# A change to a kernel

A Trainium2 kernel in raw Bass. Each change is traced through the code before it is run; then its result is given, and at the end why.

## The inputs

From the reference program:

~~~python
kernel_name = 'mk_seq_preln_d1_jaxref_r8_47c918'
_drawn_inputs = setup_inputs
def setup_inputs(seed: int=0):
    np.random.seed(seed)
    _w = jnp.asarray
    def _L0_attn_setup():
        import jax, jax.numpy as jnp
        import numpy as np
        import math
        N_HEADS = 16
        def rotate_half(x):
            x1 = x[..., :x.shape[-1] // 2]
            x2 = x[..., x.shape[-1] // 2:]
            return jnp.concatenate([-x2, x1], axis=-1)
        key = jax.random.key(seed)
        ks = jax.random.split(key, 3)
        B, S, D = (2, 256, 256)
        x = jax.random.normal(ks[0], (B, S, D), dtype=jnp.float32)
        w_qkv = jax.random.normal(ks[1], (D, 3 * D), dtype=jnp.float32) * (1.0 / math.sqrt(D))
        b_qkv = jnp.zeros((3 * D,), dtype=jnp.float32)
        w_o = jax.random.normal(ks[2], (D, D), dtype=jnp.float32) * (1.0 / math.sqrt(D))
        b_o = jnp.zeros((D,), dtype=jnp.float32)
        return {'x': x, 'w_qkv': w_qkv, 'b_qkv': b_qkv, 'w_o': w_o, 'b_o': b_o}
    _L0_attn_in = _L0_attn_setup()
    def _L0_ffn_setup():
        import jax, jax.numpy as jnp
        import numpy as np
        B, S, D_IN, D_OUT = (4, 256, 256, 256)
        EPS = 1e-10
        key = jax.random.key(seed)
        kx, kw, kb = jax.random.split(key, 3)
        x = jax.random.normal(kx, (B, S, D_IN), dtype=jnp.float32)
        weight = jax.random.normal(kw, (D_OUT, D_IN), dtype=jnp.float32) * 0.02
        bias = jax.random.normal(kb, (D_OUT,), dtype=jnp.float32) * 0.02
        return {'x': x, 'weight': weight, 'bias': bias}
    _L0_ffn_in = _L0_ffn_setup()
    _d = {'L0_attn_x': _L0_attn_in['x'], 'L0_attn_w_qkv': _L0_attn_in['w_qkv'], 'L0_attn_b_qkv': _L0_attn_in['b_qkv'], 'L0_attn_w_o': _L0_attn_in['w_o'], 'L0_attn_b_o': _L0_attn_in['b_o'], 'L0_ffn_weight': _L0_ffn_in['weight'], 'L0_ffn_bias': _L0_ffn_in['bias']}
    _x0 = _d['L0_attn_x']
    _d['L0_attn_x'] = jax.random.normal(jax.random.fold_in(jax.random.key(seed), 1), (8, 256, 256), dtype=_x0.dtype)
    del _x0
    return _d
def setup_inputs(seed=0):
    import zlib
    import numpy as np
    out = dict(_drawn_inputs(seed))
    spreads = {'L0_attn_b_qkv': (0.0, 0.1), 'L0_attn_b_o': (0.0, 0.1)}
    factors = {'L0_ffn_bias': 2.938}
    for name, (base, spread) in spreads.items():
        noise = np.random.default_rng([zlib.crc32(name.encode()), seed]).standard_normal(out[name].shape)
        drawn = base * np.exp(spread * noise) if base else spread * noise
        out[name] = jnp.asarray(drawn.astype(out[name].dtype))
    for name, factor in factors.items():
        out[name] = (out[name] * factor).astype(out[name].dtype)
    return out
~~~

## The kernel

This version passes the check below. Parts that the changes do not touch are left out, as marked.

~~~python
from contextlib import ExitStack
import numpy as np
import concourse.bass as bass
from concourse import mybir
F32 = mybir.dt.float32
F32R = mybir.dt.float32r
BF16 = mybir.dt.bfloat16
ALU = mybir.AluOpType
ACT = mybir.ActivationFunctionType
AX = mybir.AxisListType
P = 128
B, S, D = 8, 256, 256
H, HD = 16, 16
T = S // P
C = D // P
HALF = HD // 2
# ... lines 17 to 23 stand in the diff
THIRDS = 3
SESSIONS = 2 * THIRDS
SLOTS = 3
EPS = 1e-5
TERNARY_EPS = 1e-10
MASKED = -9e15
WEIGHT_SCALE = (HD ** -0.5, 1.0, 1.0)
C_ID = 0
C_COS, C_SIN = C_ID + P, C_ID + P + S
C_Q = C_SIN + S
C_K = C_Q + S
C_MASK = C_K + S
C_SHIFT = C_MASK + ROWS
C_END = C_SHIFT + 2 * P - ROWS
def do(n, step, *args):
    if 0 <= n < B:
        step(n, *args)
# ... lines 41 to 45 left out
def wait(eng, sem, value):
    if value > 0:
        eng.wait_ge(sem, value)
def spread(ap, axis, n):
    ap = ap.unsqueeze(axis)
    shape = list(ap.shape)
    shape[axis] = n
    return ap.to_broadcast(shape)
def layer_kernel(nc, x, w_qkv, b_qk, b_v, w_o, b_o, w_f, b_f, consts, out):
    ctx = ExitStack()
    with ctx:
        def sb(name, shape, dt=F32):
            return ctx.enter_context(nc.sbuf_tensor(name, shape, dt))
        def sem(name):
            return ctx.enter_context(nc.semaphore(name))
        const = sb("const", [P, C_END])
        cos_tab = const[:, C_COS:C_SIN]
        sin_tab = const[:, C_SIN:C_Q]
        ident = const[:, C_ID:C_COS]
        shift_bf = sb("shift_bf", [P, 2 * P - ROWS], BF16)
        mask_bf = sb("mask_bf", [P, Q, ROWS], BF16)
# ... lines 67 to 83 left out
        zeros_bf = sb("zeros_bf", [P, 512], BF16)
        linear_bias = sb("linear_bias", [P, 2, D])
        attn_bias = sb("attn_bias", [P, D])
        xs = sb("xs", [P, B, T, D])
        stats = sb("stats", [P, T, 6])
        mean_var = sb("mean_var", [P, T, 2])
        rstd = sb("rstd", [P, 4, T])
        minus_half = sb("minus_half", [P, T])
        xn = sb("xn", [P, T, D])
        xn_h = sb("xn_h", [P, C, S], F32R)
        xn_l = sb("xn_l", [P, C, S], F32R)
# ... lines 95 to 105 stand in the diff
        attn = sb("attn", [P, T, H, HD])
        attn_h = sb("attn_h", [P, C, S], F32R)
        attn_l = sb("attn_l", [P, C, S], F32R)
        x_bias = sb("x_bias", [P, T, D])
        x2 = sb("x2", [P, T, D])
        x2_bias = sb("x2_bias", [P, T, D])
        stats2 = sb("stats2", [P, T, 6])
        mean_var2 = sb("mean_var2", [P, T, 2])
        rstd2 = sb("rstd2", [P, 4, T])
        xn2 = sb("xn2", [P, T, D])
        xn2_h = sb("xn2_h", [P, C, S], F32R)
        xn2_l = sb("xn2_l", [P, C, S], F32R)
# ... lines 118 to 122 left out
        scoret_ps = two_banks("scoret_ps")
        def score_banks(a, m):
            return scoret_ps if a == 0 and m % 2 else score_ps
        def scoret_banks(b, m):
            return score_ps if b == B - 1 and m % 2 else scoret_ps
# ... lines 128 to 131 left out
        ident_in, tables_in, rows_const_in, masks_in, bias_in, wo_in, wf_in, linear_bias_in = (
            sem(n) for n in ("ident_in", "tables_in", "rows_const_in", "masks_in", "bias_in", "wo_in", "wf_in", "linear_bias_in"))
        wqkv_in, rows_filled = sem("wqkv_in"), sem("rows_filled")
        x_in = [sem(f"x_in{n}") for n in range(B)]
        zeros_made, ones_made, half_made, v_ones_made = (
            sem(n) for n in ("zeros_made", "ones_made", "half_made", "v_ones_made"))
        masks_made, wh_made, wl_made = sem("masks_made"), sem("wh_made"), sem("wl_made")
        bias_cols_made, attn_bias_ps, attn_bias_made = (
            sem(n) for n in ("bias_cols_made", "attn_bias_ps", "attn_bias_made"))
        wf_step, wf_sum_ps, wf_ready = sem("wf_step"), sem("wf_sum_ps"), sem("wf_ready")
        stats_step, var_made = sem("stats_step"), sem("var_made")
        rstd_step, rstd_made = sem("rstd_step"), sem("rstd_made")
# ... lines 144 to 154 stand in the diff
        o_made = [sem(f"o_made{i}") for i in range(2)]
        ot_ps, rsum_made, attn_made = sem("ot_ps"), sem("rsum_made"), sem("attn_made")
        attnt_ps, attnh_made, attnl_made = sem("attnt_ps"), sem("attnh_made"), sem("attnl_made")
        woh_made, wol_made = sem("woh_made"), sem("wol_made")
        x_bias_made, x2_bias_made = sem("x_bias_made"), sem("x2_bias_made")
        proj_ps, x2_made = sem("proj_ps"), sem("x2_made")
        stats2_step, var2_made = sem("stats2_step"), sem("var2_made")
        rstd2_step, rstd2_made = sem("rstd2_step"), sem("rstd2_made")
        xn2_made, xn2t_ps = sem("xn2_made"), sem("xn2t_ps")
        xn2h_made, xn2l_made = sem("xn2h_made"), sem("xn2l_made")
        ffn_ps, y_made, y_out = sem("ffn_ps"), sem("y_made"), sem("y_out")
        TURNS = B + 3
        def score_third(m):
# ... lines 168 to 174 stand in the diff
            return (a0_ps, a1_ps)[part] if c == B - 1 else c_ps
        def tokens(c, part):
            ts = tiles(c, part)
            return slice(ts.start * P, ts.stop * P)
        def channels_first(c, part):
            n = len(tiles(c, part)) * P
            return part_bank(c, part)[:, 0:C * n].rearrange("p (c s) -> p c s", c=C)
        def tokens_first(c, part):
            n = len(tiles(c, part))
            return part_bank(c, part)[:, 0:n * D].rearrange("p (t d) -> p t d", t=n)
        GROUP_SESSIONS = (2, 3, 5, 6)
# ... lines 186 to 188 left out
        def _(sp):
            sp.dma_start(xs[:, 0], x[0].rearrange("(t p) d -> p t d", p=P)).then_inc(x_in[0], 16)
            sp.dma_start(ident, consts[:, C_ID:C_COS]).then_inc(ident_in, 16)
            sp.dma_start(const[:, C_COS:C_Q], consts[:, C_COS:C_Q]).then_inc(tables_in, 16)
            sp.dma_start(bias_in_qk[:], b_qk).then_inc(bias_in, 16)
            sp.dma_start(xs[:, 1], x[1].rearrange("(t p) d -> p t d", p=P)).then_inc(x_in[1], 16)
            sp.dma_start(const[:, C_Q:C_MASK], consts[:, C_Q:C_MASK]).then_inc(rows_const_in, 16)
            sp.dma_start(const[:, C_MASK:C_END], consts[:, C_MASK:C_END]).then_inc(masks_in, 16)
            sp.dma_start(wf[:], w_f.rearrange("(c p) n -> p c n", p=P)).then_inc(wf_in, 16)
            sp.dma_start(wo[:], w_o.rearrange("(c p) n -> p c n", p=P)).then_inc(wo_in, 16)
            sp.dma_start(bias_v[:], b_v).then_inc(bias_in, 16)
            for i, b in enumerate((b_o, b_f)):
                sp.dma_start(linear_bias[:, i, :],
# ... lines 202 to 217 stand in the diff
                sp.dma_start(out[c].rearrange("(t p) d -> p t d", p=P)[:, ts.start:ts.stop],
                             xs[:, c, ts.start:ts.stop]).then_inc(y_out, 16)
# ... lines 220 to 227 stand in the diff
        @block.gpsimd
        def _(pool):
            nc.gpsimd.memset(zeros_bf[:], 0.0).then_inc(zeros_made, 1)
            nc.gpsimd.memset(minus_half[:], -0.5).then_inc(half_made, 1)
            def inverse_deviation(dst, mv, step_sem, made_sem, n, ts):
                ts = slice(ts.start, ts.stop)
                nc.gpsimd.tensor_scalar(dst[:, 0, ts], mv[:, ts, 1], 1.0, EPS, ALU.mult, ALU.add).then_inc(step_sem, 1)
                nc.gpsimd.tensor_scalar(dst[:, 3, ts], mv[:, ts, 0], -1.0, None, ALU.mult).then_inc(step_sem, 1)
                wait(pool, step_sem, 3 * n + 1)
                nc.gpsimd.tensor_tensor(dst[:, 1, ts], dst[:, 0, ts], minus_half[:, ts], ALU.pow).then_inc(step_sem, 1)
                wait(pool, step_sem, 3 * n + 3)
                nc.gpsimd.tensor_tensor(dst[:, 2, ts], dst[:, 3, ts], dst[:, 1, ts], ALU.mult).then_inc(made_sem, 1)
            def deviation(z):
                wait(pool, var_made, z + 1)
                wait(pool, xn_made, z)
                if z == 0:
                    wait(pool, half_made, 1)
                inverse_deviation(rstd, mean_var, rstd_step, rstd_made, z, range(T))
            def deviation2(c, part):
                wait(pool, var2_made, c + part + 1)
                wait(pool, xn2_made, c)
                inverse_deviation(rstd2, mean_var2, rstd2_step, rstd2_made, c + part, tiles(c, part))
            def fill_constants():
                nc.gpsimd.memset(ones[:], 1.0).then_inc(ones_made, 1)
                for i in range(SLOTS):
# ... lines 253 to 261 stand in the diff
                blk = probs[m // THIRDS][:, m % THIRDS].rearrange("p g (h q) -> p (g h) q", h=len(heads))[:, :, 0:P]
                nc.gpsimd.affine_select(out=blk, in_=blk, compare_op=ALU.is_ge, fill=0.0, base=0,
                                        pattern=[[0, blk.shape[1]], [1, P]],
                                        channel_multiplier=-1).then_inc(causal_done, 1)
            def add_bias(c):
                if c == 0:
                    wait(pool, attn_bias_made, 1)
                wait(pool, x2_made, c)
                nc.gpsimd.tensor_tensor(x_bias[:], xs[:, c], spread(attn_bias[:], 1, T), ALU.add).then_inc(x_bias_made, 1)
            def add_bias2(c, part):
# ... lines 272 to 276 left out
                nc.gpsimd.tensor_tensor(x2_bias[:, ts.start:ts.stop], x2[:, ts.start:ts.stop],
                                        spread(linear_bias[:, 1], 1, len(ts)), ALU.add).then_inc(x2_bias_made, 1)
            for turn in range(TURNS):
                z, a, b, c = turn, turn - 1, turn - 2, turn - 3
                do(z, deviation)
                once(turn == 0, fill_constants)
                do(c, deviation2, 0)
                once(c == B - 1, deviation2, c, 1)
                do(b, causal, 0)
                do(c, add_bias2, 0)
# ... lines 287 to 293 stand in the diff
                do(b, causal, 5)
        @block.scalar
        def _(act):
            for c in range(C):
                act.dma_start(wqkv[:, c, :], w_qkv[c * P:(c + 1) * P, :]).then_inc(wqkv_in, 16)
            def high_weights(i):
                if i == 0:
                    act.wait_ge(wqkv_in, 32)
                cols = slice(i * D, (i + 1) * D)
# ... lines 303 to 310 stand in the diff
                                                scale=rs[:, 1, t:t + 1])
                last.then_inc(made, 1)
            def first_normalise(z):
                wait(act, rstd_made, z + 1)
                wait(act, xnt_ps, z)
                normalise(xn, xs[:, z], rstd, xn_made, range(T))
            def xn_high(z):
                wait(act, xnt_ps, z + 1)
                wait(act, v_ps, z)
                nc.scalar.copy(xn_h[:].rearrange("p c s -> p (c s)"), a0_ps[:]).then_inc(xnh_made, 1)
            def v_copy(z):
                wait(act, v_ps, z + 1)
# ... lines 323 to 333 stand in the diff
                wait(act, scoret_done, SESSIONS * b + m + 1)
                nc.scalar.activation(probs[m // THIRDS][:, m % THIRDS], scoret_banks(b, m)[:], ACT.Exp).then_inc(exp_done, 1)
            def o_copy(c, octet):
                wait(act, pv_done, G * c + 2 * octet + 2)
                nc.scalar.copy(o_t[c % 2][:, octet, :], pv_ps[:]).then_inc(o_made[octet], 1)
            def high_output_weights():
                act.wait_ge(wo_in, 16)
                nc.scalar.copy(wo_h[:], wo[:]).then_inc(woh_made, 1)
            def attn_high(c, part):
                wait(act, attnt_ps, c + part + 1)
                nc.scalar.copy(attn_h[:, :, tokens(c, part)], channels_first(c, part)).then_inc(attnh_made, 1)
            def second_normalise(c, part):
                wait(act, rstd2_made, c + part + 1)
                normalise(xn2, x2, rstd2, xn2_made, tiles(c, part))
            def xn2_high(c, part):
                wait(act, xn2t_ps, c + part + 1)
                nc.scalar.copy(xn2_h[:, :, tokens(c, part)], channels_first(c, part)).then_inc(xn2h_made, 1)
            for turn in range(TURNS):
                z, a, b, c = turn, turn - 1, turn - 2, turn - 3
# ... lines 353 to 370 stand in the diff
                do(c, xn2_high, 0)
                once(c == B - 1, xn2_high, c, 1)
                do(b, exps, 4)
                do(b, o_copy, 0)
                do(b, exps, 5)
        @block.vector
        def _(dve):
            def low_weights(i):
                dve.wait_ge(wh_made, i + 1)
                cols = slice(i * D, (i + 1) * D)
                nc.vector.scalar_tensor_tensor(w_l[:, :, cols], wqkv[:, :, cols], WEIGHT_SCALE[i],
                                               w_h[:, :, cols].bitcast(F32), ALU.mult, ALU.subtract).then_inc(wl_made, 1)
            def masks():
                dve.wait_ge(masks_in, 16)
                nc.vector.tensor_copy(shift_bf[:], const[:, C_SHIFT:C_END]).then_inc(masks_made, 1)
                nc.vector.tensor_copy(mask_bf[:], spread(const[:, C_MASK:C_SHIFT], 1, Q)).then_inc(masks_made, 1)
# ... lines 387 to 391 left out
            def bias_columns():
                dve.wait_ge(bias_in, 32)
                nc.vector.tensor_copy(bias_v_cols[:], spread(bias_v[:], 2, P)).then_inc(bias_cols_made, 1)
            def add_attn_bias():
                dve.wait_ge(attn_bias_ps, 1)
                dve.wait_ge(linear_bias_in, 32)
                nc.vector.tensor_tensor(attn_bias[:], c_ps[:, 0:D], linear_bias[:, 0], ALU.add).then_inc(attn_bias_made, 1)
            def ternary_sum():
                dve.wait_ge(wf_in, 16)
                nc.vector.tensor_reduce(wf_abs[:, 0:1], wf[:], AX.XY, ALU.add,
                                        apply_absolute_value=True).then_inc(wf_step, 1)
            def ternary_weights():
# ... lines 404 to 406 left out
                nc.vector.tensor_scalar(wf_scale[:, 1:2], wf_scale[:, 0:1], TERNARY_EPS, 0.5, ALU.add, ALU.mult)
                nc.vector.tensor_scalar(wf_scale[:, 2:3], wf_scale[:, 0:1], TERNARY_EPS, -0.5, ALU.add,
# ... lines 409 to 413 left out
                nc.vector.tensor_tensor(wf_t[:], wf_up[:], wf_down[:], ALU.subtract).then_inc(wf_ready, 1)
            def statistics(n, st, mv, src, step, made, ts):
                for t in ts:
                    nc.vector.bn_stats(st[:, t], src[:, t]).then_inc(step, 1)
                for t in ts:
                    wait(dve, step, T * n + t + 1)
                    last = nc.vector.bn_aggr(mv[:, t], st[:, t])
                last.then_inc(made, 1)
            def low_output_weights():
                dve.wait_ge(woh_made, 1)
                nc.vector.tensor_tensor(wo_l[:], wo[:], wo_h[:].bitcast(F32), ALU.subtract).then_inc(wol_made, 1)
            def first_statistics(z):
                wait(dve, x_in[z], 16)
                wait(dve, rstd_made, z)
                statistics(z, stats, mean_var, xs[:, z], stats_step, var_made, range(T))
            def xn_low(z):
                wait(dve, xnh_made, z + 1)
                nc.vector.tensor_tensor(xn_l[:].rearrange("p c s -> p (c s)"), a0_ps[:],
                                        xn_h[:].bitcast(F32).rearrange("p c s -> p (c s)"),
# ... lines 433 to 439 stand in the diff
                src = (a1_ps, a0_ps)[j]
                half = [src[:, e * S:(e + 1) * S] for e in range(2)]
                offset = [bias_qk[:, 2 * j + e:2 * j + e + 1] for e in range(2)]
                for e in range(2):
                    nc.vector.scalar_tensor_tensor(rope_c[:, j, e], half[e], offset[e], cos_tab, ALU.add, ALU.mult)
                for e in range(2):
# ... lines 446 to 456 stand in the diff
                wait(dve, maxt_ps, a)
                nc.vector.tensor_reduce(neg_max[:, t, first:first + 2, heads.start:heads.stop],
                                        score_banks(a, m)[:].rearrange("p g (h k) -> p g h k", k=keys),
                                        AX.X, ALU.max, negate=True).then_inc(max_done, 1)
            def normalise_attention(c, t):
                wait(dve, ot_ps, T * c + t + 1)
                wait(dve, attnt_ps, c)
                heads = ot_banks[t][:].rearrange("p (h n) -> p h n", h=H)
                nc.vector.reciprocal(rsum[:, t], heads[:, :, HD]).then_inc(rsum_made, 1)
                wait(dve, rsum_made, T * c + t + 1)
                nc.vector.tensor_tensor(attn[:, t], heads[:, :, 0:HD], spread(rsum[:, t], 2, HD),
                                        ALU.mult).then_inc(attn_made, 1)
            def attn_low(c, part):
                wait(dve, attnh_made, c + part + 1)
                nc.vector.tensor_tensor(attn_l[:, :, tokens(c, part)], channels_first(c, part),
                                        attn_h[:, :, tokens(c, part)].bitcast(F32), ALU.subtract).then_inc(attnl_made, 1)
            def residual(c, part):
# ... lines 474 to 477 left out
                ts = slice(tiles(c, part).start, tiles(c, part).stop)
                nc.vector.tensor_tensor(x2[:, ts], tokens_first(c, part), x_bias[:, ts], ALU.add).then_inc(x2_made, 1)
# ... lines 480 to 483 left out
            def xn2_low(c, part):
                wait(dve, xn2h_made, c + part + 1)
                wait(dve, ffn_ps, c)
                nc.vector.tensor_tensor(xn2_l[:, :, tokens(c, part)], channels_first(c, part),
                                        xn2_h[:, :, tokens(c, part)].bitcast(F32), ALU.subtract).then_inc(xn2l_made, 1)
            def output(c, part):
                wait(dve, ffn_ps, c + part + 1)
                wait(dve, x2_bias_made, c + part + 1)
                ts = slice(tiles(c, part).start, tiles(c, part).stop)
                nc.vector.scalar_tensor_tensor(xs[:, c, ts], tokens_first(c, part), wf_scale[:, 0:1], x2_bias[:, ts],
                                               ALU.mult, ALU.add).then_inc(y_made, 1)
            for turn in range(TURNS):
                z, a, b, c = turn, turn - 1, turn - 2, turn - 3
                do(z, first_statistics)
                once(turn == 0, low_weights, 0)
                once(turn == 0, low_weights, 1)
                do(c, normalise_attention, 0)
                do(c, normalise_attention, 1)
                do(z, xn_low)
# ... lines 503 to 508 stand in the diff
                do(c, attn_low, 0)
                once(c == B - 1, attn_low, c, 1)
                do(c, residual, 0)
                once(c == B - 1, residual, c, 1)
# ... lines 513 to 519 stand in the diff
                once(c == B - 1, xn2_low, c, 1)
                do(a, maxima, 4)
                do(c, output, 0)
                once(c == B - 1, output, c, 1)
                do(a, maxima, 5)
                once(turn == 0, bias_columns)
                once(turn == 0, ternary_sum)
                once(turn == 1, low_output_weights)
                once(turn == 1, add_attn_bias)
                once(turn == 1, ternary_weights)
        @block.tensor
        def _(pe):
            mm = nc.tensor.matmul
            def transposed(dst, src, sig):
                for c in range(C):
                    for t in range(T):
                        last = nc.tensor.transpose(dst[:, c * S + t * P:c * S + (t + 1) * P],
                                                   src[:, t, c * P:(c + 1) * P], ident)
                last.then_inc(sig, 1)
            def keep_warm(n):
                for _ in range(n):
                    mm(c_ps[:], zeros_bf[:, 0:P], zeros_bf[:], start=True, stop=True)
# ... lines 542 to 544 left out
            def ternary_scale():
                pe.wait_ge(wf_step, 1)
                pe.wait_ge(ones_made, 1)
                mm(c_ps[:, D:D + 1], ones[:], wf_abs[:, 0:1], start=True, stop=True).then_inc(wf_sum_ps, 1)
            def value_bias():
                pe.wait_ge(bias_cols_made, 1)
                pe.wait_ge(wo_in, 16)
                for c in range(C):
                    last = mm(c_ps[:, 0:D], bias_v_cols[:, c, :], wo[:, c, :], start=c == 0, stop=c == C - 1)
                last.then_inc(attn_bias_ps, 1)
            def xn_transpose(z):
# ... lines 556 to 558 left out
                wait(pe, rope_mul, 2 * z)
                transposed(a0_ps, xn, xnt_ps)
            def qk_project(z, j):
# ... lines 562 to 566 left out
                for e in range(2):
                    cols = slice((2 * j + e) * P, (2 * j + e + 1) * P)
                    dst = (a1_ps, a0_ps)[j][:, e * S:(e + 1) * S]
                    for c in range(C):
                        mm(dst, w_h[:, c, cols], xn_h[:, c, :], start=c == 0, stop=False)
                        mm(dst, w_l[:, c, cols], xn_h[:, c, :], start=False, stop=False)
                        last = mm(dst, w_h[:, c, cols], xn_l[:, c, :], start=False, stop=c == C - 1)
                last.then_inc(qk_ps, 1)
            def v_project(z):
                wait(pe, rope_mul, 2 * z + 1)
                if z == 0:
                    wait(pe, wl_made, 3)
                cols = slice(2 * D, 3 * D)
                for t in range(T):
                    dst, toks = a1_ps[:, t * D:(t + 1) * D], slice(t * P, (t + 1) * P)
                    for c in range(C):
                        mm(dst, xn_h[:, c, toks], w_h[:, c, cols], start=c == 0, stop=False)
                        mm(dst, xn_h[:, c, toks], w_l[:, c, cols], start=False, stop=False)
                        last = mm(dst, xn_l[:, c, toks], w_h[:, c, cols], start=False, stop=c == C - 1)
# ... lines 586 to 615 stand in the diff
                    for gg in range(2):
                        step(n, m, gg, i)
# ... lines 618 to 651 stand in the diff
                for t in range(T):
                    last = nc.tensor.transpose(scoret_ps[0:H, 0, t * P:(t + 1) * P],
                                               neg_max[:, t].rearrange("p g u -> p (g u)"), ident)
                last.then_inc(maxt_ps, 1)
            def values(b, g):
                wait(pe, causal_done, SESSIONS * b + GROUP_SESSIONS[g])
                wait(pe, v_made, b + 1)
                if b == 0 and g == 0:
                    pe.wait_ge(v_ones_made, SLOTS)
                if g == 0:
                    wait(pe, attn_made, T * b)
                if g == 2:
                    wait(pe, o_made[0], b + 1)
                pr, e = probs[g // 2], g % 2
                base = (g % 2) * S
                for t in range(T):
# ... lines 668 to 676 stand in the diff
            def o_transpose(c):
                wait(pe, o_made[0], c + 1)
                wait(pe, o_made[1], c + 1)
                wait(pe, y_made, c)
                if c == 0:
                    pe.wait_ge(attn_bias_made, 1)
                    pe.wait_ge(wf_ready, 1)
                for t in range(T):
                    for g in range(G):
                        last = nc.tensor.transpose(
                            ot_banks[t][:, g * P:(g + 1) * P],
                            o_t[c % 2][:, g // 2, (g % 2) * S + t * P:(g % 2) * S + (t + 1) * P], ident)
                    last.then_inc(ot_ps, 1)
            def part_transposed(c, part, src, sig):
                ts = tiles(c, part)
                for k in range(C):
                    for t in ts:
                        last = nc.tensor.transpose(channels_first(c, part)[:, k, (t - ts.start) * P:(t - ts.start + 1) * P],
                                                   src[:, t, k * P:(k + 1) * P], ident)
                last.then_inc(sig, 1)
# ... lines 697 to 699 left out
            def attn_project(c, part):
# ... lines 701 to 703 left out
                for t in tiles(c, part):
                    dst, toks = tokens_first(c, part)[:, t - tiles(c, part).start], slice(t * P, (t + 1) * P)
                    for k in range(C):
                        mm(dst, attn_h[:, k, toks], wo_h[:, k, :], start=k == 0, stop=False)
                        mm(dst, attn_h[:, k, toks], wo_l[:, k, :], start=False, stop=False)
                        last = mm(dst, attn_l[:, k, toks], wo_h[:, k, :], start=False, stop=k == C - 1)
                last.then_inc(proj_ps, 1)
# ... lines 711 to 713 left out
            def ternary_linear(c, part):
                wait(pe, xn2l_made, c + part + 1)
                for t in tiles(c, part):
                    dst, toks = tokens_first(c, part)[:, t - tiles(c, part).start], slice(t * P, (t + 1) * P)
                    for k in range(C):
                        mm(dst, xn2_h[:, k, toks], wf_t[:, k, :], start=k == 0, stop=False)
                        last = mm(dst, xn2_l[:, k, toks], wf_t[:, k, :], start=False, stop=k == C - 1)
                last.then_inc(ffn_ps, 1)
# ... lines 722 to 751 left out
def constants():
    inv_freq = (np.float32(1.0) / np.float32(10000.0) ** (np.arange(0, HD, 2, dtype=np.float32) / np.float32(HD)))
    freq = inv_freq.astype(np.float32)[:, None] * np.arange(S, dtype=np.float32)[None, :]
    freq = freq[np.arange(P) // Q % HALF]
    for_x, for_rotated = np.sin(freq), np.cos(freq)
    table = np.zeros((P, C_END), np.float32)
    table[:, C_COS:C_SIN] = for_x
    table[:, C_SIN:C_Q] = for_rotated
    table[:, C_ID:C_COS] = np.eye(P, dtype=np.float32)
    row = np.arange(P)[:, None] % ROWS
    table[:, C_MASK:C_SHIFT] = np.where(np.arange(ROWS)[None, :] > row, np.float32(MASKED), np.float32(0))
    table[:, C_SHIFT:C_END] = np.arange(2 * P - ROWS)[None, :] == row + P - ROWS
    at = np.arange(S)
    for g in range(4):
        for t in range(T):
            for strip in range(1, STRIPS):
# ... lines 768 to 774 stand in the diff
    for part in range(2):
        for half in range(2):
            for row in range(P):
                g, i, u = row // ROWS, row // Q % HALF, row % Q
                h = 8 * (g // 2) + 4 * (u // 2) + 2 * (g % 2) + u % 2
                order.append(h * 3 * HD + part * HD + half * HALF + i)
    order += [h * 3 * HD + 2 * HD + d for h in range(H) for d in range(HD)]
    return np.array(order)
def kernel(**inputs):
    import concourse.bacc as bacc
# ... lines 785 to 801 left out
    args.append(nc.dram_tensor("out_y", (B, S, D), F32, kind="ExternalOutput").ap())
# ... lines 803 to 805 left out
~~~

## The check

Each version is built for the chip and then run in the instruction-level simulator with its race detector on. The run must end, and the outputs must be finite and agree with the reference within bounds. A version can fail by a data race, a semaphore race, a deadlock, NaN or inf, wrong values, a read of memory that it has not written, or a refusal by the build. The simulator fills memory that was never written with NaN and refuses most reads of bytes that still belong to an earlier tile.

## Change 1, to the kernel above

~~~diff
--- before.py
+++ after.py
@@ -17,7 +17,8 @@
 ROWS = 32
 STRIPS = P // ROWS
 STEP = ROWS // HALF
-MAX_ROW = ROWS - 1
+MASK_ROWS = ROWS - 2
+MOVES = 12
 Q = H // 4
 G = H // 4
 VW = 32
@@ -95,11 +96,13 @@
         rope_c = sb("rope_c", [P, 2, 2, S])
         rope_s = sb("rope_s", [P, 2, 2, S])
         roped = sb("roped", [P, 2, 2, S])
-        q_t = [sb(f"q_t{i}", [P, Q, S]) for i in range(SLOTS)]
-        k_t = [sb(f"k_t{i}", [P, Q, S]) for i in range(SLOTS)]
+        rope_h = sb("rope_h", [P, 2, 2, S], F32R)
+        rope_l = sb("rope_l", [P, 2, 2, S], F32R)
+        rows = [sb(f"rows{i}", [P, 2, 2, Q, S], F32R) for i in range(SLOTS)]
         v = [sb(f"v{i}", [P, T, H, VW]) for i in range(SLOTS)]
         neg_max = sb("neg_max", [P, T, 4, Q])
-        max_t = sb("max_t", [H, S])
+        max_h = sb("max_h", [H, S], F32R)
+        max_l = sb("max_l", [H, S], F32R)
         probs = [sb(f"probs{i}", [P, THIRDS, 2, 512]) for i in range(2)]
         o_t = [sb(f"o_t{i}", [P, 2, 512]) for i in range(2)]
         rsum = sb("rsum", [P, T, H])
@@ -144,11 +147,11 @@
         xn_made, xnt_ps, xnh_made, xnl_made = (sem(n) for n in ("xn_made", "xnt_ps", "xnh_made", "xnl_made"))
         qk_ps, v_ps, v_made = sem("qk_ps"), sem("v_ps"), sem("v_made")
         rope_mul = sem("rope_mul")
-        rope_made = [sem(f"rope_made{j}") for j in range(2)]
+        rope_made, roped_h, roped_l = ([sem(f"{n}{j}") for j in range(2)] for n in ("rope_made", "roped_h", "roped_l"))
         qk_scaled = sem("qk_scaled")
         qk_in = [sem(f"qk_in{i}") for i in range(SLOTS)]
         score_done, max_done = sem("score_done"), sem("max_done")
-        maxt_ps, maxt_made = sem("maxt_ps"), sem("maxt_made")
+        maxt_ps, maxh_made, maxl_made = sem("maxt_ps"), sem("maxh_made"), sem("maxl_made")
         max_rows = [sem(f"max_rows{i}") for i in range(SLOTS)]
         scoret_done, exp_done, causal_done = sem("scoret_done"), sem("exp_done"), sem("causal_done")
         pv_done = sem("pv_done")
@@ -168,7 +171,7 @@
             first = 2 * (1 - m // THIRDS)
             return (first, 0, range(Q), P) if m % THIRDS == 0 else (first, 1, range(2 * (m % THIRDS) - 2, 2 * (m % THIRDS)), S)
         def scoret_third(m):
-            return 2 * (m // THIRDS), m % THIRDS % 2, (range(0, 2), range(Q), range(2, Q))[m % THIRDS]
+            return 2 * (m // THIRDS), int(m % THIRDS == 0), (range(Q), range(0, 2), range(2, Q))[m % THIRDS]
         def tiles(c, part):
             return range(part, part + 1) if c == B - 1 else range(T)
         def part_bank(c, part):
@@ -202,16 +205,26 @@
                              b.rearrange("(a n) -> a n", a=1).to_broadcast([P, D])).then_inc(linear_bias_in, 16)
             for n in range(2, B):
                 sp.dma_start(xs[:, n], x[n].rearrange("(t p) d -> p t d", p=P)).then_inc(x_in[n], 16)
-            def spread_rows(z, j):
+            def move_high(z, j):
                 if z < SLOTS:
-                    wait(sp, rows_filled, 2 * (z + 1))
+                    wait(sp, rows_filled, z + 1)
                 wait(sp, scoret_done, SESSIONS * (z - SLOTS + 1))
+                wait(sp, roped_h[j], z + 1)
                 for e in range(2):
-                    wait(sp, rope_made[j], 2 * z + e + 1)
-                    sp.dma_start((q_t, k_t)[j][z % SLOTS][e:P:STEP, :, :], roped[:, j, e, :]).then_inc(qk_in[z % SLOTS], 16)
+                    for product, place in (((0, e), (1, e)), ((0, e), (0, 2 + e)))[j]:
+                        sp.dma_start(rows[z % SLOTS][place:P:STEP, product, j].bitcast(F32),
+                                     rope_h[:, j, e, :].bitcast(F32)).then_inc(qk_in[z % SLOTS], 16)
+            def move_low(z, j):
+                wait(sp, roped_l[j], z + 1)
+                for e in range(2):
+                    product, place = ((0, 2 + e), (1, e))[j]
+                    sp.dma_start(rows[z % SLOTS][place:P:STEP, product, j].bitcast(F32),
+                                 rope_l[:, j, e, :].bitcast(F32)).then_inc(qk_in[z % SLOTS], 16)
             def move_maxima(b):
-                wait(sp, maxt_made, b + 1)
-                sp.dma_start(q_t[b % SLOTS][MAX_ROW:P:ROWS, :, :], max_t[:]).then_inc(max_rows[b % SLOTS], 16)
+                for i, (made, src) in enumerate(((maxh_made, max_h), (maxl_made, max_l))):
+                    wait(sp, made, b + 1)
+                    sp.dma_start(rows[b % SLOTS][MASK_ROWS + i:P:ROWS, 1, 0].bitcast(F32),
+                                 src[:].bitcast(F32)).then_inc(max_rows[b % SLOTS], 16)
             def store(c, part):
                 wait(sp, y_made, c + part + 1)
                 ts = tiles(c, part)
@@ -220,8 +233,10 @@
             for turn in range(TURNS):
                 z, a, b, c = turn, turn - 1, turn - 2, turn - 3
                 do(b, move_maxima)
-                do(z, spread_rows, 0)
-                do(z, spread_rows, 1)
+                do(z, move_high, 0)
+                do(z, move_high, 1)
+                do(z, move_low, 0)
+                do(z, move_low, 1)
                 do(c, store, 0)
                 once(c == B - 1, store, c, 1)
             sp.wait_ge(y_out, 16 * (B + 1))
@@ -253,9 +268,13 @@
                     nc.gpsimd.memset(v[i][:, :, :, HD:VW], 1.0).then_inc(v_ones_made, 1)
             def rope_sum(z, j):
                 wait(pool, rope_mul, 2 * z + j + 1)
-                wait(pool, qk_in[(z - 1) % SLOTS], 64 * ((z - 1) // SLOTS + 1) if z > 0 else 0)
-                nc.gpsimd.tensor_tensor(roped[:, j, 0], rope_c[:, j, 0], rope_s[:, j, 0], ALU.subtract).then_inc(rope_made[j], 1)
+                wait(pool, roped_l[j], z)
+                nc.gpsimd.tensor_tensor(roped[:, j, 0], rope_c[:, j, 0], rope_s[:, j, 0], ALU.subtract)
                 nc.gpsimd.tensor_tensor(roped[:, j, 1], rope_c[:, j, 1], rope_s[:, j, 1], ALU.add).then_inc(rope_made[j], 1)
+            def rope_low(z, j):
+                wait(pool, roped_h[j], z + 1)
+                wait(pool, qk_in[(z - 1) % SLOTS], 16 * MOVES * ((z - 1) // SLOTS + 1) if z > 0 else 0)
+                nc.gpsimd.tensor_tensor(rope_l[:, j], roped[:, j], rope_h[:, j].bitcast(F32), ALU.subtract).then_inc(roped_l[j], 1)
             def causal(b, m):
                 wait(pool, exp_done, SESSIONS * b + m + 1)
                 _, _, heads = scoret_third(m)
@@ -287,7 +306,9 @@
                 once(c == B - 1, add_bias2, c, 1)
                 do(b, causal, 1)
                 do(z, rope_sum, 0)
+                do(z, rope_low, 0)
                 do(b, causal, 2)
+                do(z, rope_sum, 1)
                 do(b, causal, 3)
                 do(b, add_bias)
                 do(b, causal, 4)
@@ -303,8 +324,9 @@
                 nc.scalar.activation(w_h[:, :, cols], wqkv[:, :, cols], ACT.Copy, scale=WEIGHT_SCALE[i]).then_inc(wh_made, 1)
             def fill_rows(i):
                 act.wait_ge(rows_const_in, 16)
-                for dst, at in ((q_t, C_Q), (k_t, C_K)):
-                    nc.scalar.copy(dst[i][:], spread(const[:, at:at + S], 1, Q)).then_inc(rows_filled, 1)
+                for j, at in enumerate((C_Q, C_K)):
+                    last = nc.scalar.copy(rows[i][:, 1, j], spread(const[:, at:at + S], 1, Q))
+                last.then_inc(rows_filled, 1)
             def normalise(dst, src, rs, made, ts):
                 for t in ts:
                     last = nc.scalar.activation(dst[:, t], src[:, t], ACT.Identity, bias=rs[:, 2, t:t + 1],
@@ -323,11 +345,15 @@
                 wait(act, pv_done, G * (z - SLOTS + 1))
                 nc.scalar.copy(v[z % SLOTS][:, :, :, 0:HD],
                                a1_ps[:].rearrange("p (t h d) -> p t h d", t=T, h=H)).then_inc(v_made, 1)
-            def max_t_copy(b):
+            def rope_high(z, j):
+                wait(act, rope_made[j], z + 1)
+                wait(act, qk_in[(z - 1) % SLOTS], 16 * MOVES * ((z - 1) // SLOTS + 1) if z > 0 else 0)
+                nc.scalar.copy(rope_h[:, j], roped[:, j]).then_inc(roped_h[j], 1)
+            def max_high(b):
                 wait(act, maxt_ps, b + 1)
                 if b > 0:
-                    wait(act, max_rows[(b - 1) % SLOTS], 16 * ((b - 1) // SLOTS + 1))
-                nc.scalar.copy(max_t[:], scoret_ps[0:H, 0, 0:S]).then_inc(maxt_made, 1)
+                    wait(act, max_rows[(b - 1) % SLOTS], 32 * ((b - 1) // SLOTS + 1))
+                nc.scalar.copy(max_h[:], scoret_ps[0:H, 0, 0:S]).then_inc(maxh_made, 1)
             def exps(b, m):
                 if m % THIRDS == 0:
                     wait(act, pv_done, G * (b - 1) + 2 * (m // THIRDS) + 2)
@@ -353,18 +379,20 @@
                 once(turn == 0, high_weights, 0)
                 do(z, first_normalise)
                 do(c, o_copy, 1)
-                do(b, max_t_copy)
+                do(b, max_high)
                 once(turn == 0, high_weights, 1)
                 do(z, xn_high)
                 once(turn == 0, high_weights, 2)
                 once(turn < SLOTS, fill_rows, turn)
                 once(turn == 1, high_output_weights)
                 do(b, exps, 0)
+                do(z, rope_high, 0)
                 do(c, attn_high, 0)
                 once(c == B - 1, attn_high, c, 1)
                 do(b, exps, 1)
                 do(z, v_copy)
                 do(b, exps, 2)
+                do(z, rope_high, 1)
                 do(c, second_normalise, 0)
                 once(c == B - 1, second_normalise, c, 1)
                 do(b, exps, 3)
@@ -433,7 +461,7 @@
                                         ALU.subtract).then_inc(xnl_made, 1)
             def rope_products(z, j):
                 wait(dve, qk_ps, 2 * z + j + 1)
-                wait(dve, rope_made[j], 2 * z)
+                wait(dve, rope_made[j], z)
                 if z == 0:
                     wait(dve, qk_scaled, 2)
                     wait(dve, tables_in, 16)
@@ -446,11 +474,15 @@
                     last = nc.vector.scalar_tensor_tensor(rope_s[:, j, e], half[1 - e], offset[1 - e], sin_tab,
                                                           ALU.add, ALU.mult)
                 last.then_inc(rope_mul, 1)
-            def rope_sum(z, j):
-                wait(dve, rope_mul, 2 * z + j + 1)
-                wait(dve, qk_in[(z - 1) % SLOTS], 64 * ((z - 1) // SLOTS + 1) if z > 0 else 0)
-                nc.vector.tensor_tensor(roped[:, j, 0], rope_c[:, j, 0], rope_s[:, j, 0], ALU.subtract).then_inc(rope_made[j], 1)
-                nc.vector.tensor_tensor(roped[:, j, 1], rope_c[:, j, 1], rope_s[:, j, 1], ALU.add).then_inc(rope_made[j], 1)
+            def rope_low(z, j):
+                wait(dve, roped_h[j], z + 1)
+                wait(dve, qk_in[(z - 1) % SLOTS], 16 * MOVES * ((z - 1) // SLOTS + 1) if z > 0 else 0)
+                nc.vector.tensor_tensor(rope_l[:, j], roped[:, j], rope_h[:, j].bitcast(F32), ALU.subtract).then_inc(roped_l[j], 1)
+            def max_low(b):
+                wait(dve, maxh_made, b + 1)
+                if b > 0:
+                    wait(dve, max_rows[(b - 1) % SLOTS], 32 * ((b - 1) // SLOTS + 1))
+                nc.vector.tensor_tensor(max_l[:], scoret_ps[0:H, 0, 0:S], max_h[:].bitcast(F32), ALU.subtract).then_inc(maxl_made, 1)
             def maxima(a, m):
                 first, t, heads, keys = score_third(m)
                 wait(dve, score_done, SESSIONS * a + m + 1)
@@ -503,6 +535,7 @@
                 once(turn == 0, low_weights, 2)
                 once(turn == 0, scale_bias)
                 once(turn == 0, masks)
+                do(b, max_low)
                 do(a, maxima, 0)
                 do(z, rope_products, 0)
                 do(a, maxima, 1)
@@ -513,7 +546,7 @@
                 do(c, second_statistics, 0)
                 once(c == B - 1, second_statistics, c, 1)
                 do(z, rope_products, 1)
-                do(z, rope_sum, 1)
+                do(z, rope_low, 1)
                 do(a, maxima, 2)
                 do(a, maxima, 3)
                 do(c, xn2_low, 0)
@@ -586,30 +619,30 @@
                 last.then_inc(v_ps, 1)
             def mask(a, m, gg, strip):
                 first, _, heads, keys = score_third(m)
-                rows = slice(ROWS * (first + gg), ROWS * (first + gg + 1))
+                at = slice(ROWS * (first + gg), ROWS * (first + gg + 1))
                 cols = slice(keys - P + ROWS * strip, keys - P + ROWS * (strip + 1))
                 mm(score_banks(a, m)[:, gg].rearrange("p (h k) -> p h k", k=keys)[:, :, cols],
-                   shift_bf[rows, P - ROWS * (strip + 1):2 * P - ROWS * (strip + 1)], mask_bf[rows, 0:len(heads), :],
+                   shift_bf[at, P - ROWS * (strip + 1):2 * P - ROWS * (strip + 1)], mask_bf[at, 0:len(heads), :],
                    start=strip == 0, stop=False, skip_group_check=True, tile_position=(ROWS * (first + gg), 0))
             def score(a, m, gg, i):
                 first, t, heads, keys = score_third(m)
-                row = ROWS * (first + gg)
-                rows = slice(row, row + MAX_ROW)
-                u, last = heads[i], i == len(heads) - 1
-                made = mm(score_banks(a, m)[:, gg, i * keys:(i + 1) * keys], q_t[a % SLOTS][rows, u, t * P:(t + 1) * P],
-                          k_t[a % SLOTS][rows, u, 0:keys], start=False, stop=last, skip_group_check=True,
-                          tile_position=(row, 0))
+                row, product, u = ROWS * (first + gg), i % 2, heads[i // 2]
+                at = slice(row, row + (ROWS, MASK_ROWS)[product])
+                last = i == 2 * len(heads) - 1
+                q, k = (rows[a % SLOTS][at, product, j, u] for j in range(2))
+                made = mm(score_banks(a, m)[:, gg, i // 2 * keys:(i // 2 + 1) * keys], q[:, t * P:(t + 1) * P], k[:, 0:keys],
+                          start=False, stop=last, skip_group_check=True, tile_position=(row, 0))
                 if last and gg == 1:
                     made.then_inc(score_done, 1)
             def score_t(b, m, gg, i):
                 first, t, heads = scoret_third(m)
                 width = S - t * P
-                row = ROWS * (first + gg)
-                rows = slice(row, row + MAX_ROW + 1)
-                u = heads[i]
-                made = mm(scoret_banks(b, m)[:, gg, i * width:(i + 1) * width], k_t[b % SLOTS][rows, u, t * P:(t + 1) * P],
-                          q_t[b % SLOTS][rows, u, t * P:S], start=True, stop=True, tile_position=(row, 0))
-                if i == len(heads) - 1 and gg == 1:
+                row, product, u = ROWS * (first + gg), i % 2, heads[i // 2]
+                at = slice(row, row + ROWS)
+                q, k = (rows[b % SLOTS][at, product, j, u] for j in range(2))
+                made = mm(scoret_banks(b, m)[:, gg, i // 2 * width:(i // 2 + 1) * width], k[:, t * P:(t + 1) * P],
+                          q[:, t * P:S], start=product == 0, stop=product == 1, tile_position=(row, 0))
+                if i == 2 * len(heads) - 1 and gg == 1:
                     made.then_inc(scoret_done, 1)
             def both(n, step, m, i):
                 if 0 <= n < B:
@@ -618,34 +651,23 @@
             def session(a, b, m):
                 if 0 <= a < B:
                     if m == 0:
-                        wait(pe, qk_in[a % SLOTS], 64 * (a // SLOTS + 1))
+                        wait(pe, qk_in[a % SLOTS], 16 * MOVES * (a // SLOTS + 1))
                         if a == 0:
                             pe.wait_ge(masks_made, 2)
                     wait(pe, max_done, SESSIONS * a + m - (a == 0))
                 if 0 <= b < B:
                     if m == 0:
-                        wait(pe, max_rows[b % SLOTS], 16 * (b // SLOTS + 1))
+                        wait(pe, max_rows[b % SLOTS], 32 * (b // SLOTS + 1))
                     wait(pe, exp_done, SESSIONS * b + m - (b == B - 1 and m > 0))
                 both(a, mask, m, 0)
                 both(b, score_t, m, 0)
                 for strip in range(1, STRIPS):
                     both(a, mask, m, strip)
-                if m % THIRDS == 0:
-                    both(a, score, m, 0)
-                    both(a, score, m, 1)
-                    both(b, score_t, m, 1)
-                    both(a, score, m, 2)
-                    both(a, score, m, 3)
-                elif m % THIRDS == 1:
-                    both(b, score_t, m, 1)
-                    both(a, score, m, 0)
-                    both(b, score_t, m, 2)
-                    both(b, score_t, m, 3)
-                    both(a, score, m, 1)
-                else:
-                    both(a, score, m, 0)
-                    both(b, score_t, m, 1)
-                    both(a, score, m, 1)
+                products = 2 * len(scoret_third(m)[2])
+                for i in range(products):
+                    both(a, score, m, i)
+                    if i + 1 < products:
+                        both(b, score_t, m, i + 1)
             def maxima_transpose(b):
                 wait(pe, max_done, SESSIONS * (b + 1))
                 wait(pe, exp_done, SESSIONS * b)
@@ -668,9 +690,9 @@
                     for i in range(4):
                         gg, u = i // 2, i % 2
                         if t == 0:
-                            src = pr[:, 2 * e, gg, u * S:(u + 1) * S]
+                            src = pr[:, 1 + e, gg, u * S:(u + 1) * S]
                         else:
-                            src = pr[:, 1, gg, (2 * e + u) * P:(2 * e + u + 1) * P]
+                            src = pr[:, 0, gg, (2 * e + u) * P:(2 * e + u + 1) * P]
                         last = mm(pv_ps[VW * i:VW * (i + 1), base + t * P:base + S], v[b % SLOTS][:, t, 4 * g + i, :],
                                   src, start=t == 0, stop=t == 1)
                 last.then_inc(pv_done, 1)
@@ -768,7 +790,7 @@
                 to = ROWS * g + STEP * (t * (STRIPS - 1) + strip) + 2
                 table[to, C_Q:C_K] = (at // P == t) & (at % P < ROWS * strip)
                 table[to, C_K:C_MASK] = np.where((at // P == t) & (at % P // ROWS == strip), np.float32(MASKED), np.float32(0))
-        table[ROWS * g + MAX_ROW, C_K:C_MASK] = 1
+        table[ROWS * g + MASK_ROWS:ROWS * (g + 1), C_K:C_MASK] = 1
     return table
 def columns():
     order = []
~~~

### Trace

1. The hunks in order.
- Constants: `MAX_ROW` becomes `MASK_ROWS = 30`, and `MOVES = 12` is new.
- Buffers: `q_t`/`k_t` become `rows` [P, 2, 2, 4, 256] F32R ×3. `rope_h`, `rope_l`, `max_h` and `max_l` are new.
- Semaphores: `roped_h`, `roped_l`, `maxh_made`, `maxl_made`.
- `scoret_third`: a new order of tiles and heads.
- SP: `move_high`, `move_low`, two maxima moves, and their turn order.
- Pool: `rope_sum` for both j, `rope_low` for j=0.
- ACT: `fill_rows`, `rope_high`, `max_high`, and their places in the turn.
- DVE: the `rope_made` count, `rope_low` for j=1, `max_low`.
- PE: `mask`, `score`, `score_t`, `session`, and the indices into `probs` in `values`.
- Table: rows 30 and 31 of each strip get k = 1.

2. Do the moves compute the right product? For j=0 the high part goes to (0,e) and (1,e) and the low part to (0,2+e). For j=1 the high part goes to (0,e) and (0,2+e) and the low part to (1,e). Product 0 is then qh·kh + ql·kh, and product 1 is qh·kl plus constants. High moves are 4+4 and low moves 2+2, so 12, equal to `MOVES`. Each destination is 32 partitions × 4 × 256 and each source 128 × 256, the same number of elements. All four places of product 0 are written by DMA. Product 1 is filled first by `rows[i][:, 1, j]`. No byte is left unwritten.

3. Mask rows: the table writes `ROWS * g + STEP * (...) + 2`, rows 6 to 26, which lie at place 2 of product 1 and are not overwritten by places 0 and 1. Maxima go to rows 30 and 31, `[MASK_ROWS + i:P:ROWS, 1, 0]`, 4 partitions × 4 × 256 from [16, 256]. `score` reads 30 rows of product 1 and leaves them out; `score_t` reads 32 with k = 1. The arithmetic closes.

4. `rows_filled` now rises once per slot, after the second copy. SP waits for z+1. ScalarE's queue is strict FIFO, so the second copy's increment covers the first.

5. Accumulation: `score_t` uses `start=product == 0` for head i//2, followed by product 1 of the same head in the same bank. As the Trainium skill's PSUM page has it, a first matmul clears bits of the whole bank but not data. Head 1's start therefore leaves head 0's finished sum alone. `score` starts nothing; `mask` strip 0 cleared the bank beforehand. One row strip writes one bank per session, since `gg` selects both.

6. Session lengths: `score_third` gives 4, 2, 2 heads and the new `scoret_third` also 4, 2, 2. `products` is 8, 4, 4 and covers both. In `values`, t=0 comes from thirds 1 and 2 (`1 + e`) and t=1 from third 0. `GROUP_SESSIONS` 2, 3, 5, 6 covers thirds {0,1} and then {2}. This matches.

7. `max_low` reads `scoret_ps` after `maxh_made`, so ACT and DVE do not meet in the bank. PE overwrites the bank in session 0 only after `max_rows` ≥ 32, which needs both moves and so both readers.

8. Space: `rows` is 48 KiB against 24 KiB before. `rope_h` and `rope_l` add 8 KiB and the maxima 1 KiB. The printed buffers come to about 164 KiB; several weight buffers are left out, so the total cannot be formed. Nothing printed shows an overflow of the 208 KiB or so.

9. Counts on the rope path. `rope_products` waits for `rope_made[j]` ≥ z, one increment per z. `rope_sum` waits for `roped_l[j]` ≥ z, which follows `roped_h`, so both readers of `roped` are done. `rope_high` and `rope_low` wait for 192 increments of the previous element's moves. The counts agree.

10. The queue orders now have to be laid beside each other. Turn 0: z=0, no b. ACT reaches `rope_high(0, 0)`, which waits for `rope_made[0]` ≥ 1. Pool runs `deviation(0)`, `fill_constants`, then `rope_sum(0, 0)`, since `do(b, causal, 1)` is skipped. It passes. Turn 1: z=1, a=0, b=-1, again no causal. It passes by the same order.

11. Turn 2: z=2, a=1, b=0. ACT's printed order is `do(b, exps, 0)`, `do(z, rope_high, 0)`, attn_high (skipped, c=-1), `do(b, exps, 1)`. `rope_high(2, 0)` has `wait(act, rope_made[j], z + 1)`, that is `rope_made[0]` ≥ 3. The values from z=0 and z=1 make 2. The third comes only from Pool's `rope_sum(2, 0)`.

12. Pool's order in turn 2 is `do(b, causal, 0)`, `do(b, causal, 1)`, `do(z, rope_sum, 0)`. `causal(0, 1)` has `wait(pool, exp_done, SESSIONS * b + m + 1)`, that is `exp_done` ≥ 2. Does anything but ACT raise it? The only printed increment is at the end of `exps`. `exps(0, 0)` makes it 1; the second is `exps(0, 1)`, which stands behind `rope_high(2, 0)` on ACT.

13. So ACT waits at `rope_high(2, 0)` for Pool's `rope_sum(2, 0)`. Pool waits at `causal(0, 1)` for ACT's `exps(0, 1)`. Both queues take their instructions in program order and a wait holds everything behind it. The old code put no ACT wait on `rope_made`, so Pool's position after `causal(b, 1)` closed no cycle there. The cycle does not depend on timing.

14. Is turn 2 reached by the other engines? `exps(0, 0)` needs `scoret_done` 1, which needs the maxima moves of b=0. Those follow `maxh_made` and `maxl_made`, raised before these points on ACT and DVE. Even if another wait stopped earlier, the run would still hang.

15. The second insertion: `rope_high(z, 1)` stands after `exps(b, 2)`, and Pool's `rope_sum(z, 1)` after `causal(b, 2)`, which needs `exp_done` 6b+3 from that `exps`. That pair is consistent. Only the j=0 insertion stands one exps too early.

16. Weighing: layout, masks, accumulation and bank use are consistent. The circular wait between ACT and Pool in turn 2 holds on every schedule, and no earlier race or illegal operand was found. The forecast is a hang with `exp_done` at 1 and `rope_made[0]` at 2.

Verdict before the run: it deadlocks (chance of passing: 3 in 100).

### Result

The version deadlocked.

~~~text
DeadlockException: Deadlock detected!
simulate(): machine quiescent with 41 timeline(s) still parked — deadlock:
  core 0 I-1124: parked on SemWait { wait: SyncWait { sync_type: semaphore, id: 146, ant_name: Some("roped_h1"), wait_mode: sem_ge_imm, wait_value: Some(3), wait_reg: None }, receive_overhead_ns: 11 }
  core 0 I-112: parked on SemWait { wait: SyncWait { sync_type: semaphore, id: 145, ant_name: Some("roped_h0"), wait_mode: sem_ge_imm, wait_value: Some(3), wait_reg: None }, receive_overhead_ns: 0 }
  core 0 I-1998: parked on SemWait { wait: SyncWait { sync_type: semaphore, id: 162, ant_name: Some("exp_done"), wait_mode: sem_ge_imm, wait_value: Some(2), wait_reg: None }, receive_overhead_ns: 29 }
~~~

## Trying a fix

Steps 11 to 13 found it. `exp_done` 2 is Pool's `causal(0, 1)`, which holds `rope_sum(2, 0)`; `roped_h0` 3 awaits `rope_high(2, 0)`, and `roped_h1` 3 awaits `rope_high(2, 1)` behind it on ACT. Moving the former after `exps(b, 1)` breaks the cycle.

~~~diff
--- before.py
+++ after.py
@@ -387,8 +387,8 @@
                 once(turn == 1, high_output_weights)
                 do(b, exps, 0)
-                do(z, rope_high, 0)
                 do(c, attn_high, 0)
                 once(c == B - 1, attn_high, c, 1)
                 do(b, exps, 1)
+                do(z, rope_high, 0)
                 do(z, v_copy)
                 do(b, exps, 2)
~~~

With `exps(b, 1)` first, `exp_done` reaches 6b+2, Pool passes `causal(b, 1)` and runs `rope_sum(z, 0)`. `rope_low(z, 0)` then gets `roped_h[0]` before `causal(b, 2)`, and the j=1 pair already follows `exps(b, 2)`. No count or buffer changes. The left-out PE turn order could hide another cycle, and later turns, numerics and races have not yet been exercised; a pass is still likely. Chance of passing: 85 in 100.

The patched version passed the check.

The pass confirms that moving one ScalarE call cures the cycle; the patched version was not run on a chip. The cause gives `exp_done` 2 to Pool's `causal(0, 1)`, but PE's `wait(pe, exp_done, SESSIONS * b + m - (b == B - 1 and m > 0))` is also 2 in session 2, and I-1998 names no engine. The patch gives up issuing `rope_high(z, 0)` before `exps(b, 1)`. Pool's `rope_sum(z, 0)` between `deviation(z)` and `deviation2(c, 0)` is another place, not run.

## Why change 1 failed

A wait parked on a semaphore holds what follows it on its queue, so two engines must not each wait for work behind the other's wait. This rests on the strict FIFO that the Trainium skill's PSUM page gives ScalarE and GpSimdE. Before the change no ScalarE wait named `rope_made`, and none before `exps(b, 1)` needed the same turn's `rope_sum`, so Pool's `rope_sum` could stand behind `causal(b, 1)`. A chip would hang too (not run).

The trace in hindsight. The forecast was right, and steps 11 to 13 decided it. The message confirms that `exp_done` never reached 2, which both Pool's wait and PE's session 2 need; it does not name Pool. Recounted: 12 moves, 48 KiB of `rows`, mask rows 6 to 26, and printed buffers of about 164 KiB all hold. Step 8 rested on left-out weight buffers; the run started, so space was no obstacle. Step 15 holds, and the patched version keeps the j=1 order that it checked. It also keeps the layout, masks, accumulation and move counts of steps 2 to 9, so those doubts close in the simulator.

To carry over. When a change adds an in-order wait on one engine for another engine's result, list what stands ahead of the producer on its queue and check that none of it needs work behind the new wait, directly or through another engine, in every turn where the new wait is issued. The first turn where all pipeline stages involved are active is a good place to start.
